# A change to a kernel

A Trainium2 kernel in raw Bass. Each change is traced through the code before it is run; then its result is given, and at the end why.

## The inputs

From the reference program:

~~~python
kernel_name = 'mk_metaformer_d1_conv_nhwc768_r4_41262d'
~~~

The reference program's inputs, by name, type and shape:

~~~text
x: float32 [4, 32, 32, 192]
L0_conv_Wq: float32 [192, 192]
L0_conv_bq: float32 [192]
L0_conv_Wk: float32 [192, 192]
L0_conv_bk: float32 [192]
L0_conv_Wv: float32 [192, 192]
L0_conv_bv: float32 [192]
L0_conv_Wp: float32 [192, 192]
L0_conv_bp: float32 [192]
L0_conv_rel_h: float32 [63, 16]
L0_conv_rel_w: float32 [63, 16]
L0_ffn_w1: float32 [768, 192]
L0_ffn_b1: float32 [768]
L0_ffn_alpha_w1: float32 [768]
L0_ffn_alpha_a1: float32 [192]
L0_ffn_w2: float32 [192, 768]
L0_ffn_b2: float32 [192]
L0_ffn_alpha_w2: float32 [192]
L0_ffn_alpha_a2: float32 [768]
~~~

## The kernel

This version passes the check below. Parts that the changes do not touch are left out, as marked.

~~~python
from contextlib import ExitStack
import concourse.bass as bass
from concourse import mybir
F32 = mybir.dt.float32
F16 = mybir.dt.float16
BF16 = mybir.dt.bfloat16
ALU = mybir.AluOpType
ACT = mybir.ActivationFunctionType
AX_X = mybir.AxisListType.X
P = 128
BATCH, GRID, C = 4, 32, 192
SEQ = GRID * GRID
TOKENS = BATCH * SEQ
NH = 12
HD = C // NH
QUAD = 4
NQUAD = NH // QUAD
QC = QUAD * HD
UNITS = BATCH * NQUAD
REL = 2 * GRID - 1
HALF = C // 2
GROUP = 512
TILES = GROUP // P
GROUPS = TOKENS // GROUP
HID = 768
HT = HID // P
KT = SEQ // P
SLOT = 32
PER = 8
CHUNKS = GRID // PER
BLK = GRID // 2
MAGIC = 1.5 * 2.0 ** 23
QN, QP = -8.0, 7.0
def need(eng, sem, value):
    if not isinstance(value, int) or value > 0:
        eng.wait_ge(sem, value)
class Group:
    def __init__(self, it, s):
        self.it, self.s, self.n = it, s, it * 2 + s
        self.first = isinstance(it, int) and self.n == 0
        self.last = isinstance(it, int) and self.n == GROUPS - 1
    def after(self, k):
        return Group(self.it + (self.s + k) // 2, (self.s + k) % 2)
FIRST, LAST = Group(0, 0), Group(GROUPS // 2 - 1, 1)
# ... lines 45 to 47 left out
class Phase:
# ... lines 49 to 55 left out
    def sb(self, name, shape, dt):
        return self.stack.enter_context(self.nc.sbuf_tensor(f"{self.name}_{name}", shape, dt))
    def ps(self, name, shape, dt):
        return self.stack.enter_context(self.nc.psum_tensor(f"{self.name}_{name}", shape, dt))
    def sem(self, name):
        return self.stack.enter_context(self.nc.semaphore(f"{self.name}_{name}"))
# ... lines 62 to 69 left out
class Keep:
    def __init__(self, nc, stack, name):
        self.nc, self.stack, self.name = nc, stack, name
    sb, sem = Phase.sb, Phase.sem
class Operands(Keep):
# ... lines 75 to 82 left out
    def __init__(self, nc, stack, kept, qk_dram, v_dram, bias_dram):
# ... lines 84 to 102 left out
        first = self.mix_q[0][:, :, :, :].bitcast(F32).rearrange("p v j t -> p (v j t)")
        self.full_area, first = first[:, 0:6 * GROUP], first[:, 6 * GROUP:]
        self.diff_area, self.weight_area = first[:, 0:CHUNKS * PER * P], first[:, CHUNKS * PER * P:]
        self.bias_stored = [self.sem(f"bias_stored{i}") for i in range(2)]
# ... lines 107 to 127 left out
        for tile, at, n, pattern in marks:
# ... lines 129 to 133 left out
    def load_hot(self, sp, hot_a, hot_b, ones):
        sp.wait_ge(self.consts, 4)
        rows = [(slice(self.MAX_ROW, self.B_AT), ones, 2)]
        for part in range(2):
            rows += [(slice(self.A_AT + part, self.MAX_ROW, 2), hot_a, BLK), (slice(self.B_AT + part, P, 2), hot_b, BLK - 1)]
        for at, hot, n in rows:
            sp.dma_start(self.mix_k[0][at, :, :], hot[0:n, :].unsqueeze(1).to_broadcast([n, QUAD, SEQ])).then_inc(self.hot_out, 16)
# ... lines 141 to 147 left out
    def load_qkv(self, sp, image, i):
# ... lines 149 to 152 left out
        for r, part in enumerate((0, 0, 1, 1)):
            src = q_or_k(0, part).unsqueeze(1).to_broadcast([HD, self.VARIANTS, QUAD * SEQ])
            sp.dma_start(self.mix_q[i][r:self.A_AT:4, :, :, :].rearrange("p v j t -> p v (j t)"), src).then_inc(self.loaded[i], 16)
        for r, part in enumerate((0, 1, 0, 1)):
            sp.dma_start(self.mix_k[i][r:self.A_AT:4, :, :].rearrange("p j t -> p (j t)"), q_or_k(1, part)).then_inc(self.loaded[i], 16)
        sp.dma_start(self.v_u[i][:, :, :, :].rearrange("p k h e -> p k (h e)"),
                     self.v_dram[bass.ds(image, 1), :, :, i * QUAD * SLOT:(i + 1) * QUAD * SLOT].rearrange("b p k e -> (b p) k e")).then_inc(self.loaded[i], 16)
    def load_bias(self, sp, u, i):
# ... lines 161 to 163 left out
        for part in range(2):
            for at, n, fill in ((self.A_AT, BLK, a_parts), (self.B_AT, BLK - 1, b_parts)):
                rows = slice(at + part, at + 2 * n, 2)
                for variant, t, first in fill:
                    src = self.bias_dram[bass.ds(u, 1), part, t, first * QUAD:(first + n) * QUAD, :]
                    src = src.rearrange("u (r j) q -> (u r) (j q)", j=QUAD)
                    if fill is a_parts and variant == 3:
                        sp.dma_start(self.mix_q[i][rows, 3:5, :, :].rearrange("p v j t -> p v (j t)"),
                                     src.unsqueeze(1).to_broadcast([n, 2, QUAD * SEQ])).then_inc(self.loaded[i], 16)
                        continue
                    sp.dma_start(self.mix_q[i][rows, variant, :, :].rearrange("p j t -> p (j t)"), src).then_inc(self.loaded[i], 16)
class FfnInputs(Keep):
    N_PARAMS = 3 + NH
    def __init__(self, nc, stack, area, x, wp, bp, b1, b2, att_dram):
        super().__init__(nc, stack, "fi")
        self.wp, self.bp, self.b1, self.b2, self.att_dram = wp, bp, b1, b2, att_dram
        self.x_v = x.rearrange("(n t p) c -> n p t c", t=TILES, p=P)
        self.wp_sb = self.sb("wp_sb", [P, NQUAD, C], F32)
        area, x_len, att_len = area[:, :, :, :].bitcast(F32).rearrange("p v j t -> p (v j t)"), TILES * C, NQUAD * GROUP
        self.x_in = [area[:, s * x_len:(s + 1) * x_len].rearrange("p (t c) -> p t c", c=C) for s in range(2)]
# ... lines 184 to 194 stand in the diff
    def load_wp(self, sp):
        sp.wait_ge(self.wp_zeroed, 1)
        sp.dma_start(self.wp_sb[HD:HD + 1, 0, :], self.bp.rearrange("(o c) -> o c", o=1)).then_inc(self.params_in, 16)
        for quad in range(NQUAD):
            for head in range(QUAD):
                r = (quad * QUAD + head) * HD
                sp.dma_start(self.wp_sb[head * SLOT:head * SLOT + HD, quad, :], self.wp[r:r + HD, :]).then_inc(self.params_in, 16)
    def load(self, sp, g):
        sp.dma_start(self.att[g.s][:, :, :], self.att_dram[bass.ds(g.n, 1), :, :, :].rearrange("n p g t -> (n p) g t")).then_inc(self.att_loaded[g.s], 16)
        sp.dma_start(self.x_in[g.s][:, :, :], self.x_v[bass.ds(g.n, 1), :, :, :].rearrange("n p t c -> (n p) t c")).then_inc(self.x_loaded[g.s], 16)
def first_row(c):
    return GRID - (c % CHUNKS + 1) * PER
class RelTables(Keep):
    def __init__(self, nc, stack, ops, rel_h, rel_w):
# ... lines 209 to 212 left out
        self.rel_made, self.diff_done, self.tab_hi, self.tab_lo = (self.sem(n) for n in ("rel_made", "diff_done", "tab_hi", "tab_lo"))
# ... lines 214 to 218 left out
        self.mask_step, self.rel_in, self.own_made = (self.sem(n) for n in ("mask_step", "rel_in", "own_made"))
# ... lines 220 to 225 left out
    def load(self, sp):
        for t, src in enumerate((self.rel_h, self.rel_w)):
            for part in range(2):
                sp.dma_start(self.rel_rows[t][part * QC:(part + 1) * QC, :], src.unsqueeze(1).to_broadcast([HD, QUAD, REL])).then_inc(self.rel_in, 16)
    def make(self, dve):
        own, own2 = self.own, self.own2
        dve.wait_ge(self.mask_step, 2)
        dve.tensor_reduce(own[:, :], own2[:, :, :].rearrange("p a j -> p j a"), AX_X, ALU.add).then_inc(self.own_made, 1)
# ... lines 234 to 254 left out
    def make_low(self, dve, c):
        dve.wait_ge(self.tab_hi, c + 1)
        dve.tensor_tensor(self.table_part(c, 1), self.diff[c % CHUNKS][:, :, :], self.table_part(c, 0), ALU.subtract).then_inc(self.tab_lo, 1)
def phase_project(nc, x, wq, bq, wk, bk, wv, bv, tables, ops, prepare, qk_dram, v_dram):
    with Phase(nc, "pr") as ph:
# ... lines 260 to 265 left out
        half_neg = ph.sb("half_neg", [P, TILES], F32)
        eps = ph.sb("eps", [P, TILES], F32)
        areas = [m[:, :, :].bitcast(F32).rearrange("p j t -> p (j t)") for m in ops.mix_k]
        x_in, x_n = ([area[:, s * TILES * C:(s + 1) * TILES * C].rearrange("p (t c) -> p t c", c=C) for s in range(2)] for area in (areas[0], areas[2]))
        x_t = [areas[1][0:HALF, s * 2 * GROUP:(s + 1) * 2 * GROUP].rearrange("p (h t) -> p h t", h=2) for s in range(2)]
        stats = [ph.sb(f"stats{s}", [P, TILES, 6], F32) for s in range(2)]
        meanvar = [ph.sb(f"meanvar{s}", [P, TILES, 2], F32) for s in range(2)]
        var_eps = [ph.sb(f"var_eps{s}", [P, TILES], F32) for s in range(2)]
        rstd = [ph.sb(f"rstd{s}", [P, 3, TILES], F32) for s in range(2)]
# ... lines 275 to 281 left out
        zeroed, ident_made, consts_made, pool_consts = (ph.sem(n) for n in ("zeroed", "ident_made", "consts_made", "pool_consts"))
        x_loaded = [ph.sem(f"x_loaded{s}") for s in range(2)]
        stored = [ph.sem(f"stored{s}") for s in range(2)]
        stats_done, aggr_done, eps_done, pow_done = (ph.sem(n) for n in ("stats_done", "aggr_done", "eps_done", "pow_done"))
        newton, xn_done, xt_ready, t_done = (ph.sem(n) for n in ("newton", "xn_done", "xt_ready", "t_done"))
# ... lines 287 to 296 left out
        def _(sp):
            def load(g):
                sp.dma_start(x_in[g.s][:, :, :], x_v[bass.ds(g.n, 1), :, :, :].rearrange("n p t c -> (n p) t c")).then_inc(x_loaded[g.s], 16)
# ... lines 300 to 324 left out
        def _(pool):
# ... lines 326 to 329 left out
            def inverse_std(g):
                pool.wait_ge(aggr_done, g.n + 1)
                pool.tensor_tensor(out=var_eps[g.s][:, :], in0=meanvar[g.s][:, :, 1], in1=eps[:, :], op=ALU.add).then_inc(eps_done, 1)
                pool.wait_ge(eps_done, g.n + 1)
                pool.tensor_tensor(out=rstd[g.s][:, 0, :], in0=var_eps[g.s][:, :], in1=half_neg[:, :], op=ALU.pow).then_inc(pow_done, 1)
# ... lines 335 to 347 left out
        def _(dve):
            def normalise(g):
                x_g, st, mv, rs = x_in[g.s], stats[g.s], meanvar[g.s], rstd[g.s]
                dve.wait_ge(x_loaded[g.s], (g.it + 1) * 16)
                for t in range(TILES):
                    last = dve.bn_stats(st[:, t, :], x_g[:, t, :])
                last.then_inc(stats_done, 1)
                dve.wait_ge(stats_done, g.n + 1)
                dve.memset(rs[:, 1, :], 0.0)
                for t in range(TILES):
                    last = dve.bn_aggr(mv[:, t, :], st[:, t, :])
                last.then_inc(aggr_done, 1)
                dve.wait_ge(pow_done, g.n + 1)
                r0, r1, r2 = (rs[:, i, :] for i in range(3))
                dve.tensor_tensor(r1, r0, r0, ALU.mult).then_inc(newton, 1)
                dve.wait_ge(newton, g.n * 3 + 1)
                dve.scalar_tensor_tensor(out=r2, in0=r1, scalar=-0.5, in1=var_eps[g.s][:, :], op0=ALU.mult, op1=ALU.mult).then_inc(newton, 1)
                dve.wait_ge(newton, g.n * 3 + 2)
                dve.scalar_tensor_tensor(out=r1, in0=r2, scalar=1.5, in1=r0, op0=ALU.add, op1=ALU.mult).then_inc(newton, 1)
                dve.wait_ge(newton, g.n * 3 + 3)
                need(dve, t_done, g.n - 1)
                for t in range(TILES):
                    last = dve.tensor_scalar(x_n[g.s][:, t, :], x_g[:, t, :], mv[:, t, 0:1], rs[:, 1, t:t + 1], ALU.subtract, ALU.mult)
                last.then_inc(xn_done, 1)
# ... lines 372 to 458 left out
def phase_rel_bias(nc, tables, bias_dram, ops, prepare):
    RING = 3
    TURN_AFTER, FINISH_AFTER = (2, 4), (3, 5)
    HIGH_LEFT, LOW_LEFT = (7,), (6, 7)
    with Phase(nc, "rb") as ph:
# ... lines 464 to 476 left out
        def _(pool):
            def turn_queries(quad):
# ... lines 479 to 481 left out
                for image in range(BATCH):
                    for half in range(2):
                        pool.tensor_copy(by_column[quad % 2][:, image, half, :, :, :], q[:, image, half, :, :, :]).then_inc(q_turned, 1)
                pool.wait_ge(q_turned, (quad + 1) * 2 * BATCH)
# ... lines 486 to 488 left out
            pool.wait_ge(prep.ident_made, 1)
# ... lines 490 to 503 left out
        def _(pe):
            for i, (quad, t) in enumerate(work):
                q = q_parts[quad][:, :, :].rearrange("p b (R C r c) -> p b R C r c", R=2, C=2, r=BLK)
                if t == 1:
                    pe.wait_ge(q_turned, (quad + 1) * 2 * BATCH)
# ... lines 509 to 521 left out
        def spots(i, t, ch):
            half, first = divmod(ch * PER, BLK)
            sums = b_ps[(i * chunks + ch) % RING]
            if t == 1:
                places = []
                for part in range(2):
                    st = stage[i % 2][:, part, :, :].rearrange("p b (R C r c) -> p (b R) C r c", R=2, C=2, r=BLK)
# ... lines 529 to 531 left out
            for other in range(2):
                places = []
                for part in range(2):
                    st = stage[i % 2][:, part, :, :].rearrange("p b (R C r c) -> p b R C r c", R=2, C=2, r=BLK)
# ... lines 536 to 538 left out
        def _(act):
            def store(i):
                quad, t = work[i]
                act.wait_ge(hi_done, (i + 1) * chunks)
                act.wait_ge(lo_done, (i + 1) * chunks)
                for part in range(2):
                    dst = bias_dram.rearrange("(b g) h t r q -> g h t r b q", g=NQUAD)[quad, part, t]
                    act.dma_start(dst, stage[i % 2][:, part, :, :]).then_inc(stored[i % 2], 16)
# ... lines 547 to 562 left out
        def _(dve):
            for c in LOW_LEFT:
                tables.make_low(dve, c)
            for i, (quad, t) in enumerate(work):
                for ch in range(chunks):
                    k = i * chunks + ch
                    dve.wait_ge(hi_done, k + 1)
# ... lines 570 to 576 stand in the diff
    PIECES = QUAD * KT * 2
    PER_STEP = PIECES // STEPS
    LEAD = 3
    RING = 3
    with Phase(nc, "at") as ph:
# ... lines 582 to 593 left out
        r_ps = [ph.ps(f"r_ps{i}", [P, GROUP], F32) for i in range(RING)]
        o_ps = ph.ps("o_ps", [P, GROUP], F32)
        max_rowed, max_in, max_spread = (ph.sem(n) for n in ("max_rowed", "max_in", "max_spread"))
        scores_done, exp_done, pv_done = (ph.sem(n) for n in ("scores_done", "exp_done", "pv_done"))
        piece_done, reduced = ph.sem("piece_done"), ph.sem("reduced")
        neg_hi, neg_done = (ph.sem(n) for n in ("neg_hi", "neg_done"))
        o_out, sums_turned, inv_done, inv_spread, norm_done = (
            ph.sem(n) for n in ("o_out", "sums_turned", "inv_done", "inv_spread", "norm_done"))
        o_stored = [ph.sem(f"o_stored{i}") for i in range(2)]
# ... lines 603 to 609 left out
            def after(self, k):
                static = self.buf + k
                return Unit(self.u + k, self.image + static // 3, static)
# ... lines 613 to 616 left out
        def pieces(n):
            at = PIECES // 2 + (LEAD + n) * PER_STEP
            return list(range(at, at + PER_STEP))
        JOIN_AT, TURN_AT = {}, {}
        for half in range(2):
            for pair in range(2):
                JOIN_AT[half, pair] = ((1 - half) * KT + (pair + 1) * (KT // 2) - LEAD) % STEPS
                TURN_AT[half, pair] = JOIN_AT[half, pair] + 1
        O_AT = (LAG - 1, KT + LAG - 1)
# ... lines 626 to 631 stand in the diff
        def joined_at(n):
            return [key for key, step in JOIN_AT.items() if step == n]
        def assign(lag):
            free = list(range(RING))
# ... lines 636 to 639 left out
            for n in range(STEPS):
# ... lines 641 to 651 left out
        def wait_bank(pe, unit, *use):
# ... lines 653 to 657 left out
            if unit.last and lag == 0 and (kind == "piece" and i >= PIECES or kind == "maxima" and i < QUAD):
                pe.wait_ge(reduced, UNITS * PIECES)
                pe.wait_ge(max_in, rows_in(unit.u, QUAD + 1 if use[0] == "maxima" else 2 * QUAD - 1))
        def rows_in(u, i):
            return u * 2 * QUAD + i + 1
        @block.gpsimd
        def _(pool):
            def spread_max(unit, half, pair):
                heads, cols = slice(2 * pair, 2 * pair + 2), slice(half * GROUP, (half + 1) * GROUP)
                rows = mix_q[unit.buf][MAX_ROW:MAX_ROW + 2, :, heads, cols]
                pool.wait_ge(max_in, rows_in(unit.u, half * QUAD + 2 * pair + 1))
                pool.tensor_copy(rows[:, 1:, :, :], rows[:, 0:1, :, :].to_broadcast([2, ops.VARIANTS - 1, 2, GROUP])).then_inc(max_spread, 1)
            def normalise(unit, half):
                pool.wait_ge(inv_spread, unit.u * 2 + half + 1)
                pool.tensor_tensor(out=o_sb[half][:, :], in0=o_sb[half][:, :], in1=inv_rows[:, :], op=ALU.mult).then_inc(norm_done, 1)
            ffn_in.clear(pool)
            pool.wait_ge(ffn_in.wp_zeroed, 1)
            ops.zero_max(pool, 1)
            for pair in range(2):
                spread_max(Unit(0, 0, 0), 0, pair)
            def emit(unit):
                spread_max(unit, 1, 0)
                if not unit.first:
                    pool.wait_ge(max_spread, unit.u * 4 + 3)
                    normalise(unit.after(-1), 1)
                    pool.wait_ge(norm_done, unit.u * 2)
                if unit.first:
                    for stored in ops.bias_stored:
                        pool.wait_ge(stored, 32 * NQUAD)
                if unit.u + 2 < UNITS:
                    need(pool, pv_done, unit.u * STEPS)
                    ops.zero_max(pool, unit.after(2).buf)
                spread_max(unit, 1, 1)
                if not unit.last:
# ... lines 692 to 697 stand in the diff
            each_unit(pool, emit)
            normalise(Unit(UNITS - 1, BATCH - 1, UNITS - 1), 1)
        @block.sync
        def _(sp):
            def load(unit):
                ops.load_qkv(sp, unit.image, unit.buf)
                ops.load_bias(sp, unit.u, unit.buf)
            def store(unit, half):
                sp.wait_ge(norm_done, unit.u * 2 + half + 1)
                dst = out_dram[bass.ds(unit.image * 2 + half, 1), :, unit.quad, :].rearrange("n p t -> (n p) t")
                sp.dma_start(dst, o_sb[half][:, :]).then_inc(o_stored[half], 16)
            ops.copy_hot(sp)
            ops.load_qkv(sp, 0, 1)
            for stored in ops.bias_stored:
                sp.wait_ge(stored, 32 * 2)
            ops.load_bias(sp, 1, 1)
            ffn_in.load_wp(sp)
# ... lines 715 to 720 stand in the diff
                if not (isinstance(unit.u, int) and unit.u + 2 >= UNITS):
                    need(sp, pv_done, unit.u * STEPS)
# ... lines 723 to 733 stand in the diff
        @block.tensor
        def _(pe):
            def piece(unit, at):
                owner, i = (unit, at) if at < PIECES else (unit.after(1), at - PIECES)
                j, kh = i // (2 * TILES) % QUAD, i % 2
                qt = i // (PIECES // 2) * TILES + i // 2 % TILES
                wait_bank(pe, unit, "piece", at)
                for variant, first, n in ops.SEGMENTS:
# ... lines 742 to 746 left out
            def turn(unit, half, pair):
                owner = unit if half == 1 else unit.after(1)
                pe.wait_ge(neg_done, (owner.u * 2 + half) * 2 + pair + 1)
# ... lines 750 to 756 left out
            def scores(unit, n, j):
                half, kt = n // KT, TILE_ORDER[n % KT]
                pair = j // 2
# ... lines 760 to 767 left out
            def weigh(unit, n):
                half, at = divmod(n, KT)
                kt = TILE_ORDER[at]
                step = unit.u * STEPS + n
                pe.wait_ge(exp_done, step * 2 + 2)
                if at == 0:
                    need(pe, o_out, unit.u * 2 + half)
                for j in range(QUAD):
# ... lines 776 to 781 stand in the diff
            pe.wait_ge(loaded[0], 16 * N_LOADS)
            for n in range(STEPS):
                for half, pair in turned_at(n):
                    if half == 0:
                        turn(BEFORE_FIRST, 0, pair)
                for at in pieces(n):
                    if at >= PIECES:
                        piece(BEFORE_FIRST, at)
            def emit(unit):
                nxt = unit.after(1)
                for n in range(STEPS):
# ... lines 793 to 803 left out
                    for j in range(QUAD):
                        for at in todo[BEFORE[j]:BEFORE[j + 1]]:
                            piece(unit, at)
                        if n % KT == 0:
                            pe.wait_ge(max_in, rows_in(unit.u, n // KT * QUAD + j))
                        scores(unit, n, j)
                    for at in todo[BEFORE[QUAD]:AFTER]:
                        piece(unit, at)
                    if n >= LAG:
                        weigh(unit, n - LAG)
                    elif not unit.first:
# ... lines 815 to 820 stand in the diff
                weigh(last, n)
        @block.scalar
        def _(act):
            def exps(unit, n):
                step = unit.u * STEPS + n
                need(act, pv_done, step - PRING + 1)
                for pair in range(2):
                    act.wait_ge(scores_done, step * 2 + pair + 1)
                    act.activation(probs[n % PRING][:, 2 * pair:2 * pair + 2, :], s_ps[pair][:, :, :], ACT.Exp).then_inc(exp_done, 1)
            def row_max_in(unit, half, pair):
                owner = unit if half == 1 else unit.after(1)
                for j in (2 * pair, 2 * pair + 1):
                    act.wait_ge(max_rowed, rows_in(owner.u, half * QUAD + j))
                    act.activation(mix_q[owner.buf][MAX_ROW:MAX_ROW + 2, 0, j, half * GROUP:(half + 1) * GROUP],
                                   r_bank("maxima", half * QUAD + j)[MAX_ROW:MAX_ROW + 2, :], ACT.Copy).then_inc(max_in, 1)
            def take_out(unit, half):
                act.wait_ge(pv_done, unit.u * STEPS + (half + 1) * KT)
# ... lines 838 to 854 left out
        def _(dve):
            def reduce_piece(unit, at):
                half, i = at // (PIECES // 2) % 2, at % (PIECES // 2)
                need(dve, piece_done, unit.u * PIECES + at + 1)
                dve.tensor_reduce(piece_neg[half][:, i:i + 1], r_bank("piece", at)[:, :], AX_X, ALU.max, negate=True).then_inc(reduced, 1)
            def join_max(unit, half, pair):
                owner = unit if half == 1 else unit.after(1)
                rows, count = slice(pair * 2 * TILES, (pair + 1) * 2 * TILES), (owner.u * 2 + half) * 2 + pair + 1
                dve.wait_ge(reduced, owner.u * PIECES + half * (PIECES // 2) + (pair + 1) * (PIECES // 4))
# ... lines 864 to 868 left out
                dve.tensor_tensor(neg_max[half][:, rows, 1], row_neg[half][:, rows], neg_max[half][:, rows, 0], ALU.subtract).then_inc(neg_done, 1)
# ... lines 870 to 872 left out
            def invert(unit, half):
# ... lines 874 to 879 left out
                dve.transpose(inv_rows[:, :].rearrange("p (b c) -> p b c", c=SLOT),
                              inv[:, :].unsqueeze(2).to_broadcast([P, GROUP // SLOT, SLOT])).then_inc(inv_spread, 1)
# ... lines 882 to 888 left out
            for n in range(STEPS):
# ... lines 890 to 892 left out
                for at in pieces(n):
                    if at >= PIECES:
                        reduce_piece(BEFORE_FIRST, at)
            def emit(unit):
                for n in range(STEPS):
                    step_pieces(unit, n)
                    for half, owner in ((1, None if unit.first else unit.after(-1)), (0, unit)):
                        if owner and n == SUMS_AT[1 - half]:
# ... lines 901 to 908 stand in the diff
    def __init__(self, nc, stack, w1, aw1, aa1, w2, aw2, aw2_cols, aa2):
        super().__init__(nc, stack, "wt")
        self.dram = (w1, aw1, aa1, w2, aw2, aw2_cols, aa2)
        self.w1_t = self.sb("w1_t", [HALF, 2, HID], BF16)
        self.w2_t = self.sb("w2_t", [P, HT, C], BF16)
        self.s1 = self.sb("s1", [P, HT], F32)
# ... lines 915 to 917 left out
        self.inv_a1, self.inv_a2 = self.step[:, 4:5], self.step[:, 5:6]
        self.zeroed, self.ident_made, self.params_in, self.chained, self.turned, self.copied, self.quantised = (
            self.sem(n) for n in ("zeroed", "ident_made", "params_in", "chained", "turned", "copied", "quantised"))
# ... lines 921 to 941 left out
    def load(self, sp):
        w1, aw1, aa1, w2, aw2, aw2_cols, aa2 = self.dram
        for dst, src in ((self.w1_f[:, :, :], w1.rearrange("(t p) c -> p t c", p=P)), (self.w2_f[:, :, :], w2.rearrange("(h p) c -> p h c", h=2)),
                         (self.aw1_sb[:, :], aw1), (self.aw2_sb[:, :], aw2_cols), (self.s2_row[:, :], aw2.partition_broadcast(P)),
                         (self.aa1_row[:, :], aa1.partition_broadcast(P)), (self.aa2_row[:, :], aa2.partition_broadcast(P))):
            sp.dma_start(dst, src).then_inc(self.params_in, 16)
# ... lines 948 to 951 left out
    def scales(self, dve):
        step, link = self.step, lambda ins: self.chain(dve, ins)
        dve.wait_ge(self.params_in, 16 * 7)
# ... lines 955 to 963 left out
        for at, edge, limit, op in ((0, 10.0, QP, ALU.min), (1, -10.0, QN, ALU.max)):
            link(dve.tensor_scalar(self.bound[:, at:at + 1], self.inv_a2, edge, MAGIC, ALU.mult, ALU.add))
            link(dve.tensor_scalar(self.bound[:, 2 + at:3 + at], self.bound[:, at:at + 1], MAGIC + limit, None, op))
    def quantise(self, dve, which):
# ... lines 968 to 972 left out
        dve.tensor_scalar(out, raw, -MAGIC, None, ALU.add).then_inc(self.quantised, 1)
    def turn(self, pe, which):
        pe.wait_ge(self.quantised, which + 1)
        if which == 0:
            pe.wait_ge(self.ident_made, 1)
# ... lines 978 to 987 left out
    def finish(self, act, which):
        act.wait_ge(self.turned, which + 1)
        if which == 0:
            act.activation(self.w1_t[:, :, :], self.w_ps[0:HALF, :, 0:HID], ACT.Copy).then_inc(self.copied, 1)
        else:
            for i in range(2):
                act.activation(self.w2_t[:, 3 * i:3 * i + 3, :],
# ... lines 995 to 1017 stand in the diff
        hid_r = ph.sb("hid_r", [P, HT, GROUP], F32)
        hid_q = [ph.sb(f"hid_q{s}", [P, HT, GROUP], BF16) for s in range(2)]
        ffn = [ph.sb(f"ffn{s}", [P, TILES, C], F32) for s in range(2)]
        res = [ph.sb(f"res{s}", [P, TILES, C], F32) for s in range(2)]
        p_ps = ph.ps("p_ps", [P, TILES, 256], F32)
# ... lines 1023 to 1038 stand in the diff
        @block.sync
        def _(sp):
            def store(g):
                sp.wait_ge(res_done, g.n + 1)
                sp.dma_start(out_v[bass.ds(g.n, 1), :, :, :].rearrange("n p t c -> (n p) t c"), res[g.s][:, :, :]).then_inc(stored[g.s], 16)
            def emit(g):
                if not (g.last or g.after(1).last):
                    sp.wait_ge(y_done, g.n + 1)
                    ffn_in.load(sp, g.after(2))
                if not (g.first or g.after(-1).first):
                    store(g.after(-2))
            each_group(sp, emit)
            store(LAST.after(-1))
            store(LAST)
            for s in range(2):
                sp.wait_ge(stored[s], 16 * (GROUPS // 2))
# ... lines 1055 to 1111 stand in the diff
                dve.tensor_scalar(hid_i[:, part, :], hid_r[:, part, :], wt.bound[:, 2:3], -MAGIC, ALU.min, ALU.add).then_inc(bound_done, 1)
                dve.wait_ge(bound_done, g.n * 2 + hf + 1)
                if hf == 0:
                    need(dve, f_done, g.n - 1)
                dve.tensor_scalar(hid_q[g.s][:, part, :], hid_i[:, part, :], lowest[:, 0:1], None, ALU.max).then_inc(hq_done, 1)
            def stage_c(g):
                dve.wait_ge(f_done, g.n + 1)
                for t in range(TILES):
                    last = dve.tensor_tensor(ffn[g.s][:, t, :], f_ps[:, t, 0:C], wt.s2_row[:, :], ALU.mult)
                last.then_inc(scaled, 1)
                dve.wait_ge(scaled, g.n + 1)
# ... lines 1123 to 1150 stand in the diff
        def _(act):
            act.wait_ge(magic_made, 1)
            act.wait_ge(params_in, 16 * N_PARAMS)
            def emit(g):
                act.wait_ge(t_done, g.n + 1)
                need(act, h_done, (g.n - 1) * HT)
                act.activation(y_t[g.s][:, :, :], t_ps[0:HALF, :, :], ACT.Copy).then_inc(yt_ready, 1)
                need(act, round_done, g.n * 2)
                for t in range(HT):
                    act.wait_ge(h_done, g.n * HT + t + 1)
                    act.activation(hid[:, t, :], h_ps[t % 3][:, :], ACT.Gelu, bias=b1_sb[:, t:t + 1], scale=wt.s1[:, t:t + 1]).then_inc(gelu_done, 1)
                need(act, bound_done, g.n * 2)
                for hf in range(2):
                    part = slice(hf * half_h, (hf + 1) * half_h)
                    act.wait_ge(gelu_done, g.n * HT + (hf + 1) * half_h)
                    act.activation(hid_r[:, part, :], hid[:, part, :], ACT.Identity, bias=magic[:, 0:1], scale=wt.inv_a2).then_inc(round_done, 1)
            each_group(act, emit)
        @block.tensor
        def _(pe):
            def project(g):
# ... lines 1171 to 1180 stand in the diff
                for t in range(TILES):
                    for h in range(2):
                        last = pe.transpose(t_ps[0:HALF, h, t * P:(t + 1) * P], y_q[g.s][:, t, h * HALF:(h + 1) * HALF], ident[:, :])
                last.then_inc(t_done, 1)
                pe.wait_ge(yt_ready, g.n + 1)
                for t in range(HT):
                    need(pe, gelu_done, g.n * HT + t - 2)
                    for h in range(2):
                        last = pe.matmul(h_ps[t % 3][:, :], wt.w1_t[:, h, t * P:(t + 1) * P], y_t[g.s][:, h, :], start=(h == 0), stop=(h == 1))
                    last.then_inc(h_done, 1)
            def second(g):
                need(pe, scaled, g.n)
                pe.wait_ge(hq_done, g.n * 2 + 2)
                for t in range(TILES):
                    for k in range(HT):
# ... lines 1196 to 1204 stand in the diff
                    project(g.after(2))
                if not g.first:
                    second(g.after(-1))
            each_group(pe, emit)
            second(LAST)
def build(nc, a, out):
# ... lines 1211 to 1213 left out
    att_dram = nc.dram_tensor("att", (GROUPS, P, NQUAD, GROUP), F32).ap()
    with ExitStack() as kept:
        weights = Weights(nc, kept, a["w1"], a["alpha_w1"], a["alpha_a1"], a["w2"], a["alpha_w2"], a["alpha_w2_cols"], a["alpha_a2"])
        mix_q0 = kept.enter_context(nc.sbuf_tensor("op_mix_q0", [P, Operands.VARIANTS, QUAD, SEQ], F16))
        ffn_in = FfnInputs(nc, kept, mix_q0, a["x"], a["Wp"], a["bp"], a["b1"], a["b2"], att_dram)
        with ExitStack() as attending:
            ops = Operands(nc, attending, mix_q0, qk_dram, v_dram, bias_dram)
            weights.place(ops)
            with ExitStack() as relating:
# ... lines 1223 to 1229 stand in the diff
    import concourse.bacc as _bacc
    from concourse import mybir as _mybir
    from concourse.bass_utils import run_bass_kernel_spmd as _run
    nc = _bacc.Bacc("TRN2", target_bir_lowering=False, num_devices=1)
# ... lines 1234 to 1256 left out
~~~

## The check

Each version is built for the chip and then run in the instruction-level simulator with its race detector on. The run must end, and the outputs must be finite and agree with the reference within bounds. A version can fail by a data race, a semaphore race, a deadlock, NaN or inf, wrong values, a read of memory that it has not written, or a refusal by the build. The simulator fills memory that was never written with NaN and refuses most reads of bytes that still belong to an earlier tile.

## Change 1, to the kernel above

~~~diff
--- before.py
+++ after.py
@@ -184,11 +184,84 @@
         self.att = [area[:, 2 * x_len + s * att_len:2 * x_len + (s + 1) * att_len].rearrange("p (g t) -> p g t", t=GROUP) for s in range(2)]
         rest = area[:, 2 * (x_len + att_len):]
         self.b2_row, self.b1_sb = rest[:, 0:C], rest[:, C:C + HT]
+        rest = rest[:, C + HT:]
+        tiles = [rest[:, i * x_len:(i + 1) * x_len] for i in range(7)]
+        self.y, self.y_b = ([v.rearrange("p (t c) -> p t c", c=C) for v in tiles[at:at + 2]] for at in (0, 2))
+        self.y_n, self.y_r = (v.rearrange("p (t c) -> p t c", c=C) for v in tiles[4:6])
+        self.y_i = tiles[4].bitcast(BF16)[:, 0:x_len].rearrange("p (t c) -> p t c", c=C)
+        self.y_q = [tiles[6].bitcast(BF16)[:, s * x_len:(s + 1) * x_len].rearrange("p (t c) -> p t c", c=C) for s in range(2)]
+        self.stats = [self.sb(f"stats{s}", [P, TILES, 6], F32) for s in range(2)]
+        self.meanvar = [self.sb(f"meanvar{s}", [P, TILES, 2], F32) for s in range(2)]
+        self.var_eps = [self.sb(f"var_eps{s}", [P, TILES], F32) for s in range(2)]
+        self.rstd = [self.sb(f"rstd{s}", [P, 3, TILES], F32) for s in range(2)]
+        self.half_neg, self.eps = self.sb("half_neg", [P, TILES], F32), self.sb("eps", [P, TILES], F32)
+        self.pool_consts = self.sem("pool_consts")
+        self.proj_done, self.y_done, self.yb_done, self.stats_done, self.aggr_done, self.eps_done, self.pow_done, self.newton = (
+            self.sem(n) for n in ("proj_done", "y_done", "yb_done", "stats_done", "aggr_done", "eps_done", "pow_done", "newton"))
+        self.yn_done, self.yr_done, self.yi_done, self.yq_done, self.t_done, self.res_done = (
+            self.sem(n) for n in ("yn_done", "yr_done", "yi_done", "yq_done", "t_done", "res_done"))
         self.params_in, self.wp_zeroed = self.sem("params_in"), self.sem("wp_zeroed")
         self.x_loaded = [self.sem(f"x_loaded{s}") for s in range(2)]
         self.att_loaded = [self.sem(f"att_loaded{s}") for s in range(2)]
     def clear(self, pool):
         pool.memset(self.wp_sb[:, :, :], 0.0).then_inc(self.wp_zeroed, 1)
+        pool.memset(self.eps[:, :], 1e-5).then_inc(self.pool_consts, 1)
+        pool.memset(self.half_neg[:, :], -0.5).then_inc(self.pool_consts, 1)
+    def project_tile(self, pe, g, t, sums):
+        for quad in range(NQUAD):
+            last = pe.matmul(sums, self.att[g.s][:, quad, t * P:(t + 1) * P], self.wp_sb[:, quad, :], start=(quad == 0), stop=(quad == NQUAD - 1))
+        if t == TILES - 1:
+            last.then_inc(self.proj_done, 1)
+    def residual(self, dve, g, sums):
+        st, mv, rs, n = self.stats[g.s], self.meanvar[g.s], self.rstd[g.s], TILES // len(sums)
+        dve.wait_ge(self.x_loaded[g.s], (g.it + 1) * 16)
+        dve.wait_ge(self.proj_done, g.n + 1)
+        need(dve, self.yb_done, g.n - 1)
+        for i, part in enumerate(sums):
+            tiles = slice(i * n, (i + 1) * n)
+            last = dve.tensor_tensor(self.y[g.s][:, tiles, :], part, self.x_in[g.s][:, tiles, :], ALU.add)
+        last.then_inc(self.y_done, 1)
+        dve.wait_ge(self.y_done, g.n + 1)
+        for t in range(TILES):
+            last = dve.bn_stats(st[:, t, :], self.y[g.s][:, t, :])
+        last.then_inc(self.stats_done, 1)
+        dve.wait_ge(self.stats_done, g.n + 1)
+        dve.memset(rs[:, 1, :], 0.0)
+        for t in range(TILES):
+            last = dve.bn_aggr(mv[:, t, :], st[:, t, :])
+        last.then_inc(self.aggr_done, 1)
+    def inverse_std(self, pool, g):
+        pool.wait_ge(self.aggr_done, g.n + 1)
+        pool.tensor_tensor(out=self.var_eps[g.s][:, :], in0=self.meanvar[g.s][:, :, 1], in1=self.eps[:, :], op=ALU.add).then_inc(self.eps_done, 1)
+        pool.wait_ge(self.eps_done, g.n + 1)
+        pool.tensor_tensor(out=self.rstd[g.s][:, 0, :], in0=self.var_eps[g.s][:, :], in1=self.half_neg[:, :], op=ALU.pow).then_inc(self.pow_done, 1)
+    def normalise(self, dve, g, inv_a1):
+        mv, rs, newton = self.meanvar[g.s], self.rstd[g.s], self.newton
+        y_n, y_r, y_i = self.y_n, self.y_r, self.y_i
+        dve.wait_ge(self.pow_done, g.n + 1)
+        r0, r1, r2 = (rs[:, i, :] for i in range(3))
+        dve.tensor_tensor(r1, r0, r0, ALU.mult).then_inc(newton, 1)
+        dve.wait_ge(newton, g.n * 3 + 1)
+        dve.scalar_tensor_tensor(out=r2, in0=r1, scalar=-0.5, in1=self.var_eps[g.s][:, :], op0=ALU.mult, op1=ALU.mult).then_inc(newton, 1)
+        dve.wait_ge(newton, g.n * 3 + 2)
+        dve.scalar_tensor_tensor(out=r1, in0=r2, scalar=1.5, in1=r0, op0=ALU.add, op1=ALU.mult).then_inc(newton, 1)
+        dve.wait_ge(newton, g.n * 3 + 3)
+        need(dve, self.yq_done, g.n)
+        for t in range(TILES):
+            last = dve.tensor_scalar(y_n[:, t, :], self.y[g.s][:, t, :], mv[:, t, 0:1], rs[:, 1, t:t + 1], ALU.subtract, ALU.mult)
+        last.then_inc(self.yn_done, 1)
+        dve.wait_ge(self.yn_done, g.n + 1)
+        dve.tensor_scalar(y_r[:, :, :], y_n[:, :, :], inv_a1, MAGIC, ALU.mult, ALU.add).then_inc(self.yr_done, 1)
+        dve.wait_ge(self.yr_done, g.n + 1)
+        dve.tensor_scalar(y_i[:, :, :], y_r[:, :, :], MAGIC + QP, -MAGIC, ALU.min, ALU.add).then_inc(self.yi_done, 1)
+        dve.wait_ge(self.yi_done, g.n + 1)
+        need(dve, self.t_done, g.n - 1)
+        dve.tensor_scalar(self.y_q[g.s][:, :, :], y_i[:, :, :], QN, None, ALU.max).then_inc(self.yq_done, 1)
+    def add_b2(self, dve, g):
+        dve.wait_ge(self.y_done, g.n + 1)
+        need(dve, self.res_done, g.n - 1)
+        dve.tensor_tensor(self.y_b[g.s][:, :, :], self.y[g.s][:, :, :], self.b2_row[:, :].unsqueeze(1).to_broadcast([P, TILES, C]),
+                          ALU.add).then_inc(self.yb_done, 1)
     def load_biases(self, sp):
         for dst, src in ((self.b2_row, self.b2.partition_broadcast(P)), (self.b1_sb, self.b1)):
             sp.dma_start(dst[:, :], src).then_inc(self.params_in, 16)
@@ -570,7 +643,7 @@
                     for value, hi, lo in spots(i, t, ch):
                         last = dve.tensor_tensor(lo, value, hi, ALU.subtract)
                     last.then_inc(lo_done, 1)
-def phase_attention(nc, ops, ffn_in, out_dram):
+def phase_attention(nc, ops, ffn_in, wt, out_dram):
     STEPS = 2 * KT
     LAG = 2
     PRING = 4
@@ -626,6 +699,9 @@
         SUMS_AT = (O_AT[0] + 1, O_AT[1] + 1)
         INVERT_AT = (SUMS_AT[0] + 1, SUMS_AT[1] + 1)
         BEFORE, AFTER = (0, 1, 1, 2, 2), 3
+        HEAD_TILE = {TURN_AT[1, 1] + 1 + k: divmod(k, TILES) for k in range(2 * TILES)}
+        def head_sums(group, pair):
+            return r_ps[(2 * group + pair) % RING][:, :].rearrange("p (t c) -> p t c", c=256)[:, :, 0:C]
         bank_of, before_of, had = {}, {}, {}
         def turned_at(n):
             return [key for key, step in TURN_AT.items() if step == n]
@@ -692,6 +768,10 @@
                     spread_max(unit.after(1), 0, 0)
                 pool.wait_ge(max_spread, unit.u * 4 + (4 if unit.last else 5))
                 normalise(unit, 0)
+                if unit.last:
+                    pool.wait_ge(ffn_in.pool_consts, 2)
+                    ffn_in.inverse_std(pool, FIRST)
+                    ffn_in.inverse_std(pool, FIRST.after(1))
                 if not unit.last:
                     pool.wait_ge(norm_done, unit.u * 2 + 1)
                     spread_max(unit.after(1), 0, 1)
@@ -715,6 +795,13 @@
             def emit(unit):
                 if not unit.first:
                     store(unit.after(-1), 1)
+                if unit.last:
+                    sp.wait_ge(pv_done, unit.u * STEPS)
+                    for half in range(2):
+                        sp.wait_ge(o_stored[half], 16 * (unit.u - 1))
+                    ffn_in.load_biases(sp)
+                    ffn_in.load(sp, FIRST)
+                    ffn_in.load(sp, FIRST.after(1))
                 if unit.first:
                     for stored in ops.bias_stored:
                         sp.wait_ge(stored, 32 * NQUAD)
@@ -723,11 +810,6 @@
                     load(unit.after(2))
                 store(unit, 0)
             each_unit(sp, emit)
-            sp.wait_ge(o_stored[0], 16 * UNITS)
-            sp.wait_ge(o_stored[1], 16 * (UNITS - 1))
-            ffn_in.load_biases(sp)
-            ffn_in.load(sp, FIRST)
-            ffn_in.load(sp, FIRST.after(1))
             store(Unit(UNITS - 1, BATCH - 1, UNITS - 1), 1)
             for half in range(2):
                 sp.wait_ge(o_stored[half], 16 * UNITS)
@@ -776,6 +858,17 @@
                     last = pe.matmul(o_ps[j * SLOT:(j + 1) * SLOT, :], v_u[unit.buf][:, kt, j, :], probs[n % PRING][:, j, :],
                                      start=(at == 0), stop=(at == KT - 1), tile_position=(0, j * SLOT))
                 last.then_inc(pv_done, 1)
+            def head_tile(unit, group, t):
+                g = FIRST.after(group)
+                if t == 0:
+                    pe.wait_ge(ffn_in.att_loaded[g.s], 16)
+                if group == 0 and t == 0:
+                    pe.wait_ge(ffn_in.params_in, 16 * ffn_in.N_PARAMS)
+                    pe.wait_ge(reduced, UNITS * PIECES)
+                    pe.wait_ge(max_in, rows_in(unit.u, 2 * QUAD - 1))
+                if group == 1 and t == 2:
+                    pe.wait_ge(ffn_in.y_done, 1)
+                ffn_in.project_tile(pe, g, t, head_sums(group, t // 2)[:, t % 2, :])
             pe.wait_ge(consts, 4)
             pe.wait_ge(ops.max_zeroed, 1)
             pe.wait_ge(ops.hot_out, 16 * ops.N_HOT)
@@ -815,6 +908,8 @@
                         weigh(unit.after(-1), STEPS + n - LAG)
                     for at in todo[AFTER:]:
                         piece(unit, at)
+                    if unit.last and n in HEAD_TILE:
+                        head_tile(unit, *HEAD_TILE[n])
             each_unit(pe, emit)
             last = Unit(UNITS - 1, BATCH - 1, UNITS - 1)
             for n in range(STEPS - LAG, STEPS):
@@ -901,8 +996,15 @@
                             turn_sums(owner, half)
                         if owner and n == INVERT_AT[1 - half]:
                             invert(owner, half)
+                    if unit.last and n == INVERT_AT[1]:
+                        ffn_in.residual(dve, FIRST, [head_sums(0, pair) for pair in range(2)])
+                        ffn_in.add_b2(dve, FIRST)
+                        ffn_in.normalise(dve, FIRST, wt.inv_a1)
+                        ffn_in.residual(dve, FIRST.after(1), [head_sums(1, pair) for pair in range(2)])
+                        ffn_in.add_b2(dve, FIRST.after(1))
             each_unit(dve, emit)
             last = Unit(UNITS - 1, BATCH - 1, UNITS - 1)
+            ffn_in.normalise(dve, FIRST.after(1), wt.inv_a1)
             turn_sums(last, 1)
             invert(last, 1)
 class Weights(Keep):
@@ -995,23 +1097,12 @@
                                self.w_ps[:, i, 0:HID].rearrange("p (t c) -> p t c", c=256)[:, :, 0:C], ACT.Copy)
 def phase_ffn(nc, ffn_in, wt, out):
     with Phase(nc, "ff") as ph:
-        wp_sb, b2_row, b1_sb, x_in, att = ffn_in.wp_sb, ffn_in.b2_row, ffn_in.b1_sb, ffn_in.x_in, ffn_in.att
-        params_in, x_loaded, att_loaded, N_PARAMS = ffn_in.params_in, ffn_in.x_loaded, ffn_in.att_loaded, ffn_in.N_PARAMS
+        b1_sb, y_b, y_q = ffn_in.b1_sb, ffn_in.y_b, ffn_in.y_q
+        params_in, att_loaded, N_PARAMS = ffn_in.params_in, ffn_in.att_loaded, ffn_in.N_PARAMS
+        y_done, yb_done, yq_done, t_done, res_done = ffn_in.y_done, ffn_in.yb_done, ffn_in.yq_done, ffn_in.t_done, ffn_in.res_done
         ident = ph.sb("ident", [P, P], BF16)
         magic = ph.sb("magic", [P, 1], F32)
-        half_neg = ph.sb("half_neg", [P, TILES], F32)
-        eps = ph.sb("eps", [P, TILES], F32)
-        y = [ph.sb(f"y{s}", [P, TILES, C], F32) for s in range(2)]
-        y_b = [ph.sb(f"y_b{s}", [P, TILES, C], F32) for s in range(2)]
-        stats = [ph.sb(f"stats{s}", [P, TILES, 6], F32) for s in range(2)]
-        meanvar = [ph.sb(f"meanvar{s}", [P, TILES, 2], F32) for s in range(2)]
-        var_eps = [ph.sb(f"var_eps{s}", [P, TILES], F32) for s in range(2)]
-        rstd = [ph.sb(f"rstd{s}", [P, 3, TILES], F32) for s in range(2)]
-        y_n = ph.sb("y_n", [P, TILES, C], F32)
-        y_r = ph.sb("y_r", [P, TILES, C], F32)
-        y_q = [ph.sb(f"y_q{s}", [P, TILES, C], BF16) for s in range(2)]
         y_t = [ph.sb(f"y_t{s}", [HALF, 2, GROUP], BF16) for s in range(2)]
-        y_i = ph.sb("y_i", [P, TILES, C], BF16)
         lowest = ph.sb("lowest", [P, 1], F32)
         hid = ph.sb("hid", [P, HT, GROUP], F32)
         hid_i = ph.sb("hid_i", [P, HT, GROUP], BF16)
@@ -1023,16 +1114,13 @@
         t_ps = ph.ps("t_ps", [P, 2, GROUP], BF16)
         h_ps = [ph.ps(f"h_ps{i}", [P, GROUP], F32) for i in range(3)]
         f_ps = ph.ps("f_ps", [P, TILES, 256], F32)
-        zeroed, ident_made, pool_consts, magic_made = (ph.sem(n) for n in ("zeroed", "ident_made", "pool_consts", "magic_made"))
+        zeroed, ident_made, magic_made = (ph.sem(n) for n in ("zeroed", "ident_made", "magic_made"))
         lowest_made = ph.sem("lowest_made")
         stored = [ph.sem(f"stored{s}") for s in range(2)]
-        proj_done, y_done, yb_done, stats_done, aggr_done, eps_done, pow_done, newton = (
-            ph.sem(n) for n in ("proj_done", "y_done", "yb_done", "stats_done", "aggr_done", "eps_done", "pow_done", "newton"))
-        yn_done, yr_done, yi_done, yq_done, t_done, yt_ready = (
-            ph.sem(n) for n in ("yn_done", "yr_done", "yi_done", "yq_done", "t_done", "yt_ready"))
+        yt_ready = ph.sem("yt_ready")
         h_done, gelu_done, round_done, bound_done, hq_done = (
             ph.sem(n) for n in ("h_done", "gelu_done", "round_done", "bound_done", "hq_done"))
-        f_done, scaled, res_done = (ph.sem(n) for n in ("f_done", "scaled", "res_done"))
+        f_done, scaled = (ph.sem(n) for n in ("f_done", "scaled"))
         block = ph.block()
         out_v = out.rearrange("(n t p) c -> n p t c", t=TILES, p=P)
         half_h = HT // 2
@@ -1055,57 +1143,12 @@
         @block.gpsimd
         def _(pool):
             make_identity(pool, ident, zeroed, ident_made)
-            pool.memset(eps[:, :], 1e-5).then_inc(pool_consts, 1)
-            pool.memset(half_neg[:, :], -0.5).then_inc(pool_consts, 1)
-            pool.wait_ge(pool_consts, 2)
-            pool.wait_ge(params_in, 16 * N_PARAMS)
-            def inverse_std(g):
-                pool.wait_ge(aggr_done, g.n + 1)
-                pool.tensor_tensor(out=var_eps[g.s][:, :], in0=meanvar[g.s][:, :, 1], in1=eps[:, :], op=ALU.add).then_inc(eps_done, 1)
-                pool.wait_ge(eps_done, g.n + 1)
-                pool.tensor_tensor(out=rstd[g.s][:, 0, :], in0=var_eps[g.s][:, :], in1=half_neg[:, :], op=ALU.pow).then_inc(pow_done, 1)
-            inverse_std(FIRST)
-            inverse_std(FIRST.after(1))
             def emit(g):
                 if not (g.last or g.after(1).last):
-                    inverse_std(g.after(2))
+                    ffn_in.inverse_std(pool, g.after(2))
             each_group(pool, emit)
         @block.vector
         def _(dve):
-            def residual(g):
-                st, mv, rs = stats[g.s], meanvar[g.s], rstd[g.s]
-                dve.wait_ge(x_loaded[g.s], (g.it + 1) * 16)
-                dve.wait_ge(proj_done, g.n + 1)
-                dve.tensor_tensor(y[g.s][:, :, :], p_ps[:, :, 0:C], x_in[g.s][:, :, :], ALU.add).then_inc(y_done, 1)
-                dve.wait_ge(y_done, g.n + 1)
-                for t in range(TILES):
-                    last = dve.bn_stats(st[:, t, :], y[g.s][:, t, :])
-                last.then_inc(stats_done, 1)
-                dve.wait_ge(stats_done, g.n + 1)
-                dve.memset(rs[:, 1, :], 0.0)
-                for t in range(TILES):
-                    last = dve.bn_aggr(mv[:, t, :], st[:, t, :])
-                last.then_inc(aggr_done, 1)
-            def normalise(g):
-                mv, rs = meanvar[g.s], rstd[g.s]
-                dve.wait_ge(pow_done, g.n + 1)
-                r0, r1, r2 = (rs[:, i, :] for i in range(3))
-                dve.tensor_tensor(r1, r0, r0, ALU.mult).then_inc(newton, 1)
-                dve.wait_ge(newton, g.n * 3 + 1)
-                dve.scalar_tensor_tensor(out=r2, in0=r1, scalar=-0.5, in1=var_eps[g.s][:, :], op0=ALU.mult, op1=ALU.mult).then_inc(newton, 1)
-                dve.wait_ge(newton, g.n * 3 + 2)
-                dve.scalar_tensor_tensor(out=r1, in0=r2, scalar=1.5, in1=r0, op0=ALU.add, op1=ALU.mult).then_inc(newton, 1)
-                dve.wait_ge(newton, g.n * 3 + 3)
-                for t in range(TILES):
-                    last = dve.tensor_scalar(y_n[:, t, :], y[g.s][:, t, :], mv[:, t, 0:1], rs[:, 1, t:t + 1], ALU.subtract, ALU.mult)
-                last.then_inc(yn_done, 1)
-                dve.wait_ge(yn_done, g.n + 1)
-                dve.tensor_scalar(y_r[:, :, :], y_n[:, :, :], wt.inv_a1, MAGIC, ALU.mult, ALU.add).then_inc(yr_done, 1)
-                dve.wait_ge(yr_done, g.n + 1)
-                dve.tensor_scalar(y_i[:, :, :], y_r[:, :, :], MAGIC + QP, -MAGIC, ALU.min, ALU.add).then_inc(yi_done, 1)
-                dve.wait_ge(yi_done, g.n + 1)
-                need(dve, t_done, g.n - 1)
-                dve.tensor_scalar(y_q[g.s][:, :, :], y_i[:, :, :], QN, None, ALU.max).then_inc(yq_done, 1)
             def stage_b(g, hf):
                 part = slice(hf * half_h, (hf + 1) * half_h)
                 dve.wait_ge(round_done, g.n * 2 + hf + 1)
@@ -1123,28 +1166,20 @@
                 dve.wait_ge(yb_done, g.n + 1)
                 need(dve, stored[g.s], g.it * 16)
                 dve.tensor_tensor(res[g.s][:, :, :], ffn[g.s][:, :, :], y_b[g.s][:, :, :], ALU.add).then_inc(res_done, 1)
-            def add_b2(g):
-                dve.wait_ge(y_done, g.n + 1)
-                need(dve, res_done, g.n - 1)
-                dve.tensor_tensor(y_b[g.s][:, :, :], y[g.s][:, :, :], b2_row[:, :].unsqueeze(1).to_broadcast([P, TILES, C]), ALU.add).then_inc(yb_done, 1)
             dve.memset(magic[:, :], MAGIC).then_inc(magic_made, 1)
             dve.tensor_scalar(lowest[:, :], wt.bound[:, 3:4], -MAGIC, None, ALU.add).then_inc(lowest_made, 1)
             dve.wait_ge(lowest_made, 1)
-            residual(FIRST)
-            normalise(FIRST)
-            residual(FIRST.after(1))
-            add_b2(FIRST)
             def emit(g):
-                if not g.last:
-                    normalise(g.after(1))
+                if not (g.first or g.last):
+                    ffn_in.normalise(dve, g.after(1), wt.inv_a1)
                 stage_b(g, 0)
                 if not (g.last or g.after(1).last):
-                    residual(g.after(2))
+                    ffn_in.residual(dve, g.after(2), [p_ps[:, :, 0:C]])
                 stage_b(g, 1)
                 if not g.first:
                     stage_c(g.after(-1))
-                if not g.last:
-                    add_b2(g.after(1))
+                if not (g.first or g.last):
+                    ffn_in.add_b2(dve, g.after(1))
             each_group(dve, emit)
             stage_c(LAST)
         @block.scalar
@@ -1171,10 +1206,7 @@
                 pe.wait_ge(att_loaded[g.s], (g.it + 1) * 16)
                 need(pe, y_done, g.n)
                 for t in range(TILES):
-                    for quad in range(NQUAD):
-                        last = pe.matmul(p_ps[:, t, 0:C], att[g.s][:, quad, t * P:(t + 1) * P], wp_sb[:, quad, :],
-                                         start=(quad == 0), stop=(quad == NQUAD - 1))
-                last.then_inc(proj_done, 1)
+                    ffn_in.project_tile(pe, g, t, p_ps[:, t, 0:C])
             def hidden(g):
                 pe.wait_ge(yq_done, g.n + 1)
                 need(pe, yt_ready, g.n)
@@ -1196,9 +1228,6 @@
                         last = pe.matmul(f_ps[:, t, 0:C], hid_q[g.s][:, k, t * P:(t + 1) * P], wt.w2_t[:, k, :], start=(k == 0), stop=(k == HT - 1))
                 last.then_inc(f_done, 1)
             pe.wait_ge(ident_made, 1)
-            pe.wait_ge(params_in, 16 * N_PARAMS)
-            project(FIRST)
-            project(FIRST.after(1))
             def emit(g):
                 hidden(g)
                 if not (g.last or g.after(1).last):
@@ -1223,7 +1252,7 @@
                 tables = RelTables(nc, relating, ops, a["rel_h"], a["rel_w"])
                 phase_project(nc, a["x"], a["Wq"], a["bq"], a["Wk"], a["bk"], a["Wv"], a["bv"], tables, ops, weights, qk_dram, v_dram)
                 phase_rel_bias(nc, tables, bias_dram, ops, weights)
-            phase_attention(nc, ops, ffn_in, att_dram)
+            phase_attention(nc, ops, ffn_in, weights, att_dram)
         phase_ffn(nc, ffn_in, weights, out)
 def kernel(**inputs):
     import numpy as _np
~~~

### Trace

1. Hunks in order.
- `FfnInputs.__init__`: `y`, `y_b`, `y_n`, `y_r`, `y_i`, `y_q` are carved from `mix_q0` after `b1_sb`. `y_i` overlays `y_n` (`tiles[4]`). The statistics tiles and FFN semaphores move here. `clear` gains two memsets. `project_tile`, `residual`, `inverse_std`, `normalise` and `add_b2` become methods.
- `phase_attention` takes `wt`. `HEAD_TILE` and `head_sums` reuse the `r_ps` banks.
- Pool: two `inverse_std` calls in the last unit.
- SP: bias, `att` and `x` loads move to the start of the last unit, with new waits on `pv_done` and `o_stored`.
- PE: `head_tile` in the last unit.
- DVE: groups 0 and 1 are processed during attention.
- `phase_ffn`: allocations and prologues are removed, and the `emit` conditions change.

2. Constants and space. UNITS = 12, KT = 8, STEPS = 16, last unit u = 11. `JOIN_AT[1,1]` = (0+8-3)%16 = 5, so `TURN_AT[1,1]` = 6. `HEAD_TILE` puts group 0 at steps 7 to 10 and group 1 at steps 11 to 14. With O_AT = (1, 9), SUMS_AT = (2, 10) and INVERT_AT = (3, 11). `load_bias` writes variants `3:5`, so VARIANTS is at least 5 and the area holds at least 5·4·1024/2 = 10240 floats. The use is 1536 + 3072 + 198 + 7·768 = 10182, which fits. The byte offset 4806·4 is aligned for F32 and BF16.

3. Is `mix_q0` free when the loads land? The Unit constructor is left out. `load_qkv(sp, 0, 1)` and `static // 3` indicate buffer u mod 3, so buffer 0 last serves unit 9. `sp.wait_ge(pv_done, 176)` means unit 10's last `weigh` is complete. That follows all of unit 9's scores through `exp_done` and `scores_done`. ACT's row-max writes precede `exps` that fed those weighs. `zero_max` stops at `unit.u + 2 < UNITS`, which targets buffer 2 for u = 9. The overlay is closed by the `pv_done` wait.

4. The `att_dram` read. `ffn_in.load(sp, FIRST)` reads `att_dram[0]` for all quads, and the second load reads `att_dram[1]`. `store` writes row `unit.image * 2 + half`, so the writers are units 0, 1 and 2, both halves. Each store adds 16 to `o_stored[half]`. The question is which stores the new wait covers.

5. Count at the start of `emit(11)`. `store(u, 0)` has been issued for u = 0..10, which is 11 stores. `store(unit.after(-1), 1)` has just been issued for unit 10, which is also 11 stores. Each semaphore therefore ends at 176 once everything issued has landed. The new wait is `16 * (unit.u - 1)` = 160, ten stores, with an eleventh outstanding on the same semaphore.

6. Can mixed increments meet 160? The Trainium skill, "DMA: Bandwidth & Descriptors", states that two DMAs in flight on one semaphore can fill a count with the later one's partial increments. The test is whether stores 10 and 11 on one semaphore can overlap. Store 11 waits for `norm_done`, which follows the rewrite of `o_sb[half]` in `take_out`. That rewrite has to follow store 10's read of the same buffer. The lines of `take_out` after its first wait are left out, so the `o_stored` wait there is not visible.

7. If `take_out` holds that wait, the order is as follows: store 10 is complete, ACT rewrites `o_sb`, Pool normalises, and SP issues store 11. The value 160 is then reached exactly, before store 11 exists, and SP knows this through `norm_done`. The new wait is met by stores 1..10 alone. If store 11's increments arrive before SP tests, the value is larger, but 160 was still first reached by the same ten stores. The reader needs only stores 1..3. The concern stays open only on unseen lines. The printed reuse of a single `o_sb[half]` forces the serial order.

8. PSUM banks for the head tiles. `head_sums(0,0)` is `r_ps[0]`, `(0,1)` is `r_ps[1]`, `(1,0)` is `r_ps[2]` and `(1,1)` is `r_ps[0]` again. The first `head_tile` waits for `reduced` ≥ 768, all pieces, and for `max_in` ≥ rows_in(11, 7) = 96, all row-max copies. In unit 11, pieces below 64 are `32 + (3+n)·4`, which end at step 4. The last turn is at step 6, so both counts are reachable by step 7. Bank 0 is reused at group 1, t = 2, after `y_done` ≥ 1. That increment rides the second add, the one that reads `r_ps[1]`. The first add, which reads `r_ps[0]`, is ahead of it in DVE's strict FIFO, per the Trainium skill, "PSUM — Partial Sum Buffer". Two tiles share a bank at columns 0 and 256, but the first group is finished before the second `start` clears bits, and data survives that. The body of `turn_sums` is in left-out lines. The printed call passes DVE, so it is not a PE turn.

9. Deadlock check at DVE step 11. `turn_sums(11,0)` comes at step 10, `invert(11,0)` at step 11, and then the head work. `residual(FIRST)` needs `proj_done` 1, from PE step 10. `normalise(FIRST)` needs `pow_done` 1. Pool reaches it after `normalise(unit, 0)`, which needs `inv_spread` from the invert just issued. PE step 13 needs `y_done` 1, which is already given. `residual(1)` needs `proj_done` 2 from PE step 14. Steps 11 to 14 need only `exp_done` and that `y_done`, because `o_out` is waited for at step 10. SP's loads need `pv_done` 176, produced at PE step 1 of unit 11, and `norm_done` for (10,1), from DVE step 3. `params_in` totals 13 + 2 = 15 = N_PARAMS DMAs. No cycle forms.

10. Who orders the `b2_row` read? `add_b2(FIRST)` has no `params_in` wait. PE waits for `params_in` ≥ 240 before tile 0, DVE waits for `proj_done`, and `add_b2` follows. The chain covers it. `wt.inv_a1` comes from DVE in an earlier phase.

11. The overlay of `y_i` on `y_n`. The `y_i` write follows `yr_done`, which marks the read of `y_n` as complete. The next `y_n` write follows `need(yq_done, g.n)`, which marks the read of `y_i` as complete. `y_r` is rewritten after `yn_done`, itself after `yq_done` and `yi_done`. Rewrites of `y[s]` wait for `yb_done` ≥ n-1. The `normalise` reads of `y` end at the `yn_done` wait.

12. Counts in the FFN phase. On entry `proj_done`, `y_done`, `yb_done`, `aggr_done`, `pow_done` and `yq_done` are all 2. `emit(0)` does `residual(2)`. `emit(1)` does `normalise(2)` and `add_b2(2)` after `stage_c(0)`, which gives `res_done` 1. `emit(6)` does `normalise(7)`, and `emit(7)` only drains. `each_group` is left out. `Group` permits a register `it`, and `.first` works only for an int, but `after(-1).first` already depends on that peeling. The removed Pool `params_in` wait guarded nothing that Pool reads. The PE one guarded `wp_sb`, which `head_tile` now covers.

13. Weighing. No printed line shows a certain fault. The riskiest access is the early `att_dram` load behind `o_stored` ≥ 160 with an eleventh store outstanding. It is closed by `sp.wait_ge(norm_done, ...)` in `store` together with the serial reuse of `o_sb`. A semaphore-race report there is the main remaining possibility, and a race on the reused `r_ps` banks comes second. The forecast is a pass.

Verdict before the run: it passes the check (chance of passing: 57 in 100).

### Result

The version failed with a data race.

~~~text
RaceCondition: Serialization hazard (Pool instruction with Q7 core 6 writing SBUF partitions 96-111 then Pool instruction with Q7 core 0 writing SBUF partitions 96-111): the earlier instruction is Pool instruction #131 and engine Pool is only synchronized with Pool instructions through #129 when the current instruction issues; two Q7 cores both reading, or both writing, the same 16 SBUF partitions at the same time can corrupt data and hang the Pool engine (seen on trn2 hardware). Make the Pool engine wait for the earlier instruction's completion before it issues the current one.
Earlier instruction:
I-1838 :  PL Memset out=[dt.float32@fi_half_neg_set:[[4, 128], [1, 4]]] mode=Const constant=3204448256  update:S[fi_pool_consts]++1
Current instruction:
I-1840 :  PL Memset wait:S[fi_wp_zeroed]>=1 out=[dt.float32@op_mix_q1_set+983040:[[10240, 2], [1, 10240]]] mode=Const constant=0  update:S[op_max_zeroed]++1
~~~

## Trying a fix

The earlier instruction, #131, is the `half_neg` memset that the change added to `clear`. It starts at partition 0, so Q7 core 6 writes partitions 96-111. The current instruction is the `zero_max` memset on `op_mix_q1`: offset 983040 over row length 10240 starts it at partition 96, where core 0 does the writing. Between them stands only `wp_zeroed` >= 1, raised by the first memset of `clear`; Pool is therefore synchronized through #129 and both new memsets, `eps` and `half_neg`, may be running. The printed wait for `pool_consts` >= 2 comes only in the last unit. A repair can wait for both memsets before `zero_max`. Waiting beside `wp_zeroed` does so without moving any memset. The added `inverse_std` calls start at partition 0, like their Pool neighbours, and need no such wait.

~~~diff
--- before.py
+++ after.py
@@ -749,4 +749,5 @@
             ffn_in.clear(pool)
             pool.wait_ge(ffn_in.wp_zeroed, 1)
+            pool.wait_ge(ffn_in.pool_consts, 2)
             ops.zero_max(pool, 1)
             for pair in range(2):
~~~

Both increments of `pool_consts` come from memsets issued just before the wait, so 2 is reached without another engine and no deadlock arises. The shifted `zero_max` then starts after every memset of `clear`. The later wait for 2 is redundant and harmless, and no space is added. What remains is a fault hidden behind this early stop: the reused `r_ps` banks, the loads into `mix_q0`, or the `o_stored` wait at 160, whose safety likely rests on `take_out`. Chance of passing: 77 in 100.

The patched version passed the check.

The run confirms that Pool's wait for `pool_consts` >= 2 removes the reported hazard and that no other fault the checker looks for stays hidden behind it; the patched version was not run on a chip. The patch cures the fault. It gives up only the overlap of `zero_max` with the `eps` and `half_neg` memsets. The same wait in the last unit is now redundant and could go.

## Why change 1 failed

The deciding rule comes from the message: two Q7 cores must not both read, or both write, the same 16 partitions at once, even in different tensors. The Trainium skill, "GPSIMD Engine Reference", agrees that consecutive Pool instructions are no barrier between cores. Before the change, the `wp_sb` memset ended `clear`, so the wait for it covered the last Pool instruction there. The message reports corruption and hangs on trn2. No chip run is shown.

The trace in hindsight. Step 1 noted "`clear` gains two memsets", and no step asked whether they need ordering against the next Pool instruction on another tensor. The printed code gave a sign that they might: a wait already stood between `clear` and `zero_max`, which write different tensors.

Step 12 listed only the removed `params_in` waits. It missed that `pool.wait_ge(pool_consts, 2)` had stood directly after these memsets and was moved to the last unit. The body of `zero_max` is left out, and its start partition is taken from the message; the two memsets that nothing waits for before `zero_max` stand in printed lines. Step 13 is therefore wrong in its forecast of a pass and in "A semaphore-race report there is the main remaining possibility".

Step 8 is wrong in "The printed call passes DVE": `turn_sums(owner, half)` passes no engine and only stands in the DVE block. Step 9 is wrong in "need only `exp_done` and that `y_done`": at step 11 `head_tile` also waits for `ffn_in.att_loaded[g.s]` of group 1, although SP's loads, traced in the same step, supply it.

Step 7 is wrong in "forces the serial order": the reuse of `o_sb[half]` calls for that order, and only a wait enforces it. Step 13 called the `o_stored` risk "closed" although step 7 rested on an unseen wait. If that wait is there, the eleventh store's increments are ordered after the ten that were counted, and they are safe. The wait for 160 and the `r_ps` reuse remain in the patched version, and the checker did not object to them. The counts 10182, 176, 160, 768 and 96 recount correctly.

To carry over. When Pool instructions are added or moved into a Pool stream, look for an earlier and a later Pool instruction whose operands start at different partitions, so that different cores both read, or both write, the same 16 partitions. The later one must wait for the earlier one's completion, even on a different tensor. The three 128-partition memsets of `clear` have no wait between them in the patched version: they start at the same partition, so one core serves the same partitions in each.
